# A change to a kernel

A Trainium2 kernel in raw Bass. Each change is traced through the code before it is run; then its result is given, and at the end why.

## The inputs

From the reference program:

~~~python
kernel_name = 'mk_audio_tower_d1_tok_audfeat1024_r4_4cb25a'
~~~

The reference program's inputs, by name, type and shape:

~~~text
x: float32 [32, 375, 256]
L0_tok_Wv: float32 [256, 256]
L0_tok_bv: float32 [256]
L0_tok_Wo: float32 [256, 256]
L0_tok_bo: float32 [256]
L0_tok_decay_w: float32 [32]
L0_attn_wq: float32 [256, 256]
L0_attn_bq: float32 [256]
L0_attn_wk: float32 [256, 256]
L0_attn_bk: float32 [256]
L0_attn_wv: float32 [256, 256]
L0_attn_bv: float32 [256]
L0_attn_wo: float32 [256, 256]
L0_attn_bo: float32 [256]
L0_ffn_router_w: float32 [256, 16]
L0_ffn_wg_r: float32 [16, 256, 64]
L0_ffn_wu_r: float32 [16, 256, 64]
L0_ffn_wd_r: float32 [16, 64, 256]
L0_ffn_wg_s: float32 [2, 256, 128]
L0_ffn_wu_s: float32 [2, 256, 128]
L0_ffn_wd_s: float32 [2, 128, 256]
~~~

## The kernel

This version passes the check below. Parts that the changes do not touch are left out, as marked.

~~~python
from contextlib import ExitStack
import concourse.bass as bass
from concourse import mybir
F32 = mybir.dt.float32
F32R = mybir.dt.float32r
BF16 = mybir.dt.bfloat16
I32 = mybir.dt.int32
U32 = mybir.dt.uint32
ALU = mybir.AluOpType
ACT = mybir.ActivationFunctionType
AX = mybir.AxisListType
P = 128
# ... lines 13 to 56 left out
def attention_phase(nc, sem, sh, front, experts, h2_dram, x_sorted, y_sorted, pages_cleared,
                    x, tok_Wv, tok_bv, tok_Wo, tok_bo, decay_w, wq, bq, wk, bk, wv, bv, wo, bo):
    S, D, NT, T, B = sh.S, sh.D, sh.NT, sh.T, sh.B
# ... lines 60 to 67 left out
    with ExitStack() as ctx:
        def sb(name, shape, dt=F32):
            return ctx.enter_context(nc.sbuf_tensor(name, shape, dt))
        bank = [ctx.enter_context(nc.psum_tensor(f"bank{i}", [P, BANK], F32)) for i in range(8)]
        bank_max, bank_exp = bank[0:3], bank[3:5]
        bank_pv = bank[5]
        bank_dense = bank[6:8]
        ident = sb("ident", [P, P])
        own_row = sb("own_row", [P, 2, P], BF16)
        causal = sb("causal", [P, 2, 4, P], BF16)
# ... lines 78 to 115 left out
        sums = sb("sums", [P, S])
# ... lines 117 to 145 left out
        even_kept = sem("even_kept")
# ... lines 147 to 164 left out
        row = flat1[0:1, 2304:2304 + P + BAND]
# ... lines 166 to 172 left out
        one = resid[0][0:1, 2, 0:1]
# ... lines 174 to 178 left out
        with nc.Block() as block:
# ... lines 180 to 225 left out
            def _(eng):
                eng.memset(row, 0.0).then_inc(row_set, 1)
                eng.memset(ident[:, :], 0.0).then_inc(zeroed, 1)
                eng.memset(causal[:, :, :, :], 0.0).then_inc(zeroed, 1)
                eng.memset(own_row[:, :, :], 0.0).then_inc(zeroed, 1)
# ... lines 231 to 233 left out
                for c in range(2):
                    rows = slice(64 * c, 64 * c + 64)
                    eng.wait_ge(idents, 1 + 4 * c)
                    for h in range(2):
                        eng.affine_select(out=own_row[rows, h, :], in_=own_row[rows, h, :],
                                          compare_op=ALU.not_equal, fill=1.0, base=64 * h, pattern=[[-1, P]],
                                          channel_multiplier=1).then_inc(idents, 1)
                        eng.affine_select(out=causal[rows, h, :, :], in_=causal[rows, h, :, :],
# ... lines 242 to 251 left out
            def _(eng):
# ... lines 253 to 268 left out
                for _ in range(9):
                    eng.matmul(bank[6][:, 0:BANK], own_row[:, 0, :], causal[:, 0, :, :], start=True, stop=True)
# ... lines 271 to 329 left out
        class Step:
            def __init__(self, b, i, first_dense):
# ... lines 332 to 336 left out
                self.attend = 0 <= self.real < B
                self.finish = 0 <= self.real - 1 < B
# ... lines 339 to 342 left out
            def names(b):
                mix, front, maxima, attend, finish = (0 <= b + d < B for d in (3, 2, 1, 0, -1))
                return (["hid0", "hid1"] * front + ["val0"] * maxima
                        + ["nT0", "nT1", "q0", "q1", "k0", "k1"] * front
                        + ["out0", "out1"] * finish + ["conv0", "conv1"] * mix + ["val1"] * maxima)
            def at(self, stage_shift, per, c):
                return (self.b + stage_shift) * per + c + self.i * (2 * per)
# ... lines 350 to 375 left out
        MAX_UNITS = [(0, (0, 1, 2, 3)), (1, (0, 1)), (1, (2, 3)), (2, (0,)), (2, (1,)), (2, (2,)), (2, (3,))]
        EXP_UNITS = [(2, (0, 1, 2, 3)), (1, (0, 1)), (1, (2, 3)), (0, (0,)), (0, (1,)), (0, (2,)), (0, (3,))]
        KEYS_OF = [P, 2 * P, S]
# ... lines 379 to 384 left out
        with nc.Block() as block:
            @block.tensor
            def _(eng):
# ... lines 388 to 415 left out
                                          band[0:kk, 0:n], start=(t == 0), stop=(t == NT - 1),
                                          skip_group_check=True)
                    close(last)
                def by_token(st, name, tiles, lhs, rhs):
                    ps = open_bank(st, name)
                    for n, t in enumerate(tiles):
                        tok = slice(t * P, t * P + T[t])
                        last = split_rows(ps, ps[0:T[t], n * D:(n + 1) * D],
                                          [([lhs[0][:, k, tok], lhs[1][:, k, tok]],
                                            [rhs[0][:, k, :], rhs[1][:, k, :]]) for k in range(2)], n == 0)
                    close(last)
                def hid_rows(st, n):
                    if n == 0:
                        eng.wait_ge(dense_read, st.read_before("conv1"))
                    by_token(st, f"hid{n}", [(0, 1), (2,)][n], mixed, w_mix)
                def normed_T(st, j):
                    ps = open_bank(st, f"nT{j}")
                    if j == 0:
                        eng.wait_ge(normed_done, st.at(2, NT, NT))
                    for t in range(NT):
                        last = eng.transpose(ps[:, t * P:t * P + T[t]], normed[0:T[t], t, j * P:(j + 1) * P],
                                             ident[0:T[t], 0:T[t]])
                    close(last)
                def query_key(st, name, j, w):
                    ps = open_bank(st, f"{name}{j}")
                    if name == "q" and j == 0:
                        par, k = st.product("nT1")
                        eng.wait_ge(dense_read, k + 1)
                    src = nT[st.b % 2]
                    close(split_product(ps[:, 0:S], [([w[0][:, k, j * P:(j + 1) * P], w[1][:, k, j * P:(j + 1) * P]],
                                                      [src[0][:, k, :], src[1][:, k, :]]) for k in range(2)]))
                def values(st, n):
                    by_token(st, f"val{n}", [(0, 1), (2,)][n], nT[(st.b + 1) % 2], w_v)
                def out_rows_(st, n):
                    if n == 0:
                        eng.wait_ge(attn_done, st.at(-1, 2, 2))
                    by_token(st, f"out{n}", [(0, 1), (2,)][n], attnT, w_o)
                def open_max(st, g, u):
                    n = g * UNITS + u
                    if u == 0 and g % 2 == 0:
                        eng.wait_ge(rows_loaded[(st.b + 1) % 2][g // 2], st.turn(1, 208, 208))
                    if not (st.b + 1 == 0 and isinstance(st.i, int) and n < 3):
                        eng.wait_ge(max_taken, st.at(1, GROUPS * UNITS, n + 1 - units_since_same_bank(n)))
                def scores_for_max(st, g, u, m):
                    ps = max_bank(g * UNITS + u)
                    t, heads = MAX_UNITS[u]
                    q, k = q_rows[(st.b + 1) % 2], k_rows[(st.b + 1) % 2]
                    w = KEYS_OF[t]
                    rows, slot = slice(64 * (g % 2), 64 * (g % 2) + 64), 4 * (g // 2) + heads[m]
                    last = eng.matmul(ps[0:T[t], m * w:(m + 1) * w], q[rows, slot, t * P:t * P + T[t]],
                                      k[rows, slot, 0:w], start=False, stop=(m == len(heads) - 1),
                                      skip_group_check=True)
                    if m == len(heads) - 1:
                        last.then_inc(max_scores, 1)
                def hide_later_keys(g, u):
                    ps = max_bank(g * UNITS + u)
                    t, heads = MAX_UNITS[u]
                    w, d, m = KEYS_OF[t], T[t], len(heads)
                    rows = slice(64 * (g % 2), 64 * (g % 2) + 64)
                    for h in (1, 0):
                        part, first = min(64, d - 64 * h), 64 * h
                        dst = ps[0:d, 0:m * w].rearrange("q (m w) -> q m w", w=w)[:, :, t * P + first:t * P + d]
                        group = slice(rows.start, rows.start + part)
                        eng.matmul(dst, own_row[group, h, 0:d], causal[group, h, 0:m, first:d],
                                   start=(h == 1), stop=False, skip_group_check=True)
                def open_exp(st, g, u):
                    n = g * UNITS + u
                    if u == 0 and g % 2 == 0:
                        eng.wait_ge(max_loaded[st.b % 2][g // 2], st.turn(0, 64, 64))
                    if not (st.b == 0 and isinstance(st.i, int) and n < 2):
                        eng.wait_ge(exp_done, st.at(0, GROUPS * UNITS, n - 1))
                def scores_for_exp(st, g, u, m):
                    ps = bank_exp[(g * UNITS + u) % 2]
                    t, heads = EXP_UNITS[u]
                    q, k = q_rows[st.b % 2], k_rows[st.b % 2]
                    w = CUT[t]
                    c, slot = 1 - g % 2, 4 * (g // 2) + heads[m]
                    last = eng.matmul(ps[0:T[t], m * w:(m + 1) * w],
                                      k[64 * c:64 * c + 64, slot, t * P:t * P + T[t]],
                                      q[64 * c:64 * c + 64, slot, t * P:S],
# ... lines 496 to 501 stand in the diff
                        hide_later_keys(g, u)
                    if st.attend:
                        open_exp(st, g, u)
# ... lines 505 to 510 stand in the diff
                    par = (st.b + shift) % 2
                    e = 1 - g % 2
                    if g == 0 and t == 0:
                        eng.wait_ge(dense_read, st.read_before("val1"))
                    if t == 0 and not (st.b + shift == 0 and isinstance(st.i, int) and g == 0):
                        eng.wait_ge(odd_kept if g % 2 else even_kept, st.at(shift, 2, g // 2 + g % 2))
                    if t == 0:
                        eng.wait_ge(probs_masked, st.at(shift, GROUPS * NT, g * NT + NT))
                    kk = T[t]
                    for j in range(4):
                        last = eng.matmul(bank_pv[32 * j:32 * j + 32, t * P:S],
                                          val[par][0:kk, t, 4 * (g // 2) + j, 32 * e:32 * e + 32],
                                          probs[g % 2][0:kk, j, OFF[t]:OFF[t] + CUT[t]],
                                          start=(t == 0), stop=(t == NT - 1),
                                          tile_position=(0, 32 * j), skip_group_check=True)
                    if t == NT - 1:
                        last.then_inc(pv_done, 1)
                def spin(count):
                    for _ in range(count):
                        eng.matmul(bank_pv[:, 0:BANK], own_row[:, 0, :], causal[:, 0, :, :], start=True, stop=True)
                def step(st):
                    opening = isinstance(st.i, int)
                    for n in range(GROUPS * UNITS):
                        g, u = divmod(n, UNITS)
# ... lines 535 to 541 stand in the diff
                        if u == 4:
                            for t in range(NT):
                                if g == 0 and st.finish:
                                    products_with_values(st, 3, -1, t)
                                if g > 0 and st.attend:
                                    products_with_values(st, g - 1, 0, t)
                        if n == 7 and st.maxima:
                            values(st, 0)
                        if n == 9 and st.front:
                            normed_T(st, 0)
                            normed_T(st, 1)
                        if n in (13, 15) and st.front:
                            query_key(st, "q", (13, 15).index(n), w_q)
# ... lines 555 to 560 stand in the diff
                            conv(st, (24, 27).index(n))
# ... lines 562 to 568 stand in the diff
            @block.scalar
            def _(eng):
                def take_hi(st, name, dst, rows=P, bias=None):
                    par, k = st.product(name)
                    eng.wait_ge(dense_done, k + 1)
                    src = bank_dense[par][0:rows, 0:S]
                    if bias is None:
                        ins = eng.activation(dst, src, ACT.Copy)
                    else:
                        ins = eng.activation(dst, src, ACT.Identity, bias=bias)
                    ins.then_inc(dense_hi, 1)
                def normalise(st):
                    eng.wait_ge(shift_done, st.at(2, 1, 1))
                    for t in range(NT):
                        eng.activation(normed[0:T[t], t, :], hid[st.b % 2][0:T[t], t, :], ACT.Identity,
                                       bias=shift_by[0:T[t], t:t + 1], scale=rstd[0:T[t], t:t + 1])\
                            .then_inc(normed_done, 1)
                def keep(st, g, shift):
                    half, e = g // 2, 1 - g % 2
                    if not (isinstance(st.i, int) and st.b + shift == 0 and half == 0):
                        eng.wait_ge(joined, st.at(shift, 2, half))
                    eng.wait_ge(pv_done, st.at(shift, GROUPS, g + 1))
                    eng.activation(sum_of[e][:, :], bank_pv[:, 0:S], ACT.Copy, scale=strip_half[:, 1 - e:2 - e])
                    eng.activation(attn_of[e][:, :], bank_pv[:, 0:S], ACT.Copy, scale=strip_half[:, e:e + 1])\
                        .then_inc(odd_kept if e else even_kept, 1)
                def exps(st, g, u):
                    n = g * UNITS + u
                    if u == 0 and not (isinstance(st.i, int) and st.b == 0 and g < 2):
                        eng.wait_ge(pv_done, st.at(0, GROUPS, g - 1))
                    if isinstance(st.i, int) and st.b == 0 and (g, u) == (1, 0):
                        eng.wait_ge(w_o_split, 1)
                    eng.wait_ge(exp_scores, st.at(0, GROUPS * UNITS, n + 1))
                    t, heads = EXP_UNITS[u]
                    w = CUT[t]
                    first = heads[0]
                    eng.activation(probs[g % 2][0:T[t], first:first + len(heads), OFF[t]:OFF[t] + w],
                                   bank_exp[n % 2][0:T[t], 0:len(heads) * w].rearrange("k (m w) -> k m w", w=w),
                                   ACT.Exp).then_inc(exp_done, 1)
                def clear_pages(st, rows):
                    cleared = rows.rearrange("r d -> (r d)").rearrange("(b p a c) -> b p a c", b=B, p=P, a=2)
                    eng.dma_start(cleared[st.b + 2 * st.i],
                                  zeros[:, :].rearrange("p (a c) -> p a c", a=1).broadcast_to([P, 2, FILL]))\
                        .then_inc(pages_cleared, 16)
                def first_key_rows(st, half):
                    if half == 0:
                        _, k = st.product("k1")
                        eng.wait_ge(dense_read, k + 1)
                        eng.wait_ge(rows_cleared, 2)
                    for c in range(2):
                        for n, part in enumerate((0, 1, 0)):
                            eng.dma_start(k_rows[0][ROWS[c] + 16 * n:ROWS[c] + 16 * n + 16, 4 * half:4 * half + 4, :]
                                          .bitcast(F32),
                                          k_flat[part][64 * half:64 * half + 64, c, :].bitcast(F32)
                                          ).then_inc(rows_loaded[0][half], 16)
                def step(st):
                    opens = isinstance(st.i, int) and st.b == -2
                    for n in range(GROUPS * UNITS):
                        g, u = divmod(n, UNITS)
                        if opens and n in (20, 27):
                            first_key_rows(st, (20, 27).index(n))
                        if st.attend:
                            exps(st, g, u)
                        if n == 14 and st.attend:
                            clear_pages(st, x_sorted)
                        if n == 16 and st.attend:
                            clear_pages(st, y_sorted)
                        if n == 5 and st.finish:
                            keep(st, 3, -1)
                        if n == 7 and st.front:
                            normalise(st)
                        if st.front and n in (9, 10):
                            take_hi(st, f"nT{n - 9}", nT[st.b % 2][0][:, n - 9, :])
                        if n in (11, 18) and st.attend:
                            keep(st, (11, 18).index(n), 0)
                        if st.front and n == 13:
                            if not (isinstance(st.i, int) and st.b == -2):
                                for h in range(2):
                                    eng.wait_ge(rows_loaded[(st.b + 1) % 2][h], st.turn(1, 208, 208))
                        if st.front and n in (13, 15):
                            j = (13, 15).index(n)
# ... lines 649 to 655 left out
                        if n == 25 and st.attend:
# ... lines 657 to 659 left out
            def _(eng):
# ... lines 661 to 663 left out
                def take_lo(st, name, dst, hi, rows=P, bias=None):
                    par, k = st.product(name)
                    eng.wait_ge(dense_hi, st.hi_at + [m for m in HI if m in st.dense].index(name) + 1)
                    src = bank_dense[par][0:rows, 0:S]
# ... lines 668 to 673 left out
                def maxima(st, g, u):
                    n = g * UNITS + u
                    eng.wait_ge(max_scores, st.at(1, GROUPS * UNITS, n + 1))
                    t, heads = MAX_UNITS[u]
                    hf, e = g // 2, g % 2
                    w = KEYS_OF[t]
# ... lines 680 to 735 left out
                def gather_sums(st, half, shift, piece):
# ... lines 737 to 740 left out
                    else:
                        if piece == 1:
                            eng.wait_ge(sums_ready, st.at(shift, 2, half + 1))
                        cols = slice((piece - 1) * (S // 4), piece * (S // 4))
                        eng.reciprocal(recip[:, cols], sums[:, cols]).then_inc(recip_done, 1)
                def step(st):
                    for n in range(GROUPS * UNITS):
                        g, u = divmod(n, UNITS)
                        if st.finish and n == 25:
# ... lines 750 to 754 left out
                        if st.finish and n == 21:
# ... lines 756 to 762 left out
                        if n == 4 and st.attend:
# ... lines 764 to 769 left out
                        if st.finish and n in HALF_1_AT:
# ... lines 771 to 778 left out
                        if st.attend and n in HALF_0_AT:
# ... lines 780 to 797 left out
            def _(eng):
# ... lines 799 to 816 left out
                def normalise(st, half, shift):
                    if shift == 0:
                        if st.finish:
# ... lines 820 to 831 left out
                def join(st, half, shift):
# ... lines 833 to 835 left out
                    eng.wait_ge(even_kept, st.at(shift, 2, half + 1))
# ... lines 837 to 840 left out
                def residual(st):
                    par = (st.b + 1) % 2
                    eng.wait_ge(dense_read, st.read_before("hid1"))
                    if st.finish:
# ... lines 845 to 855 left out
                def step(st):
# ... lines 857 to 860 left out
                    for g in range(GROUPS):
                        if st.attend:
                            for t in reversed(range(NT)):
                                mask(st, g, t)
                        if g == 0 and st.finish:
                            join(st, 1, -1)
                        if g == 1 and st.finish:
                            normalise(st, 1, -1)
                        if g == 1 and st.attend:
# ... lines 870 to 872 left out
                    if st.attend:
# ... lines 874 to 876 left out
            def _(eng):
# ... lines 878 to 890 left out
                def rows(st, half, name):
# ... lines 892 to 898 left out
                    if st.attend and name == "q":
# ... lines 900 to 906 left out
                    if name == "q":
                        at, slots = MAX_ROW, slice(4 * half, 4 * half + 4)
# ... lines 909 to 935 left out
                def step(st):
                    if st.attend:
# ... lines 938 to 940 left out
                    if st.front:
                        rows(st, 0, "q")
                        if not opening(st):
                            rows(st, 0, "k")
                    if st.maxima:
                        max_rows(st, 0, 1)
                    if st.finish:
# ... lines 948 to 950 left out
                    if st.front:
                        rows(st, 1, "q")
                        if not opening(st):
                            rows(st, 1, "k")
# ... lines 955 to 966 left out
    def at(self, shift, per=1, c=0):
        return (self.b + shift) * per + c + self.i * (self.unroll * per)
    def turn(self, shift, ring, per, c=0):
        return ((self.b + shift) // ring) * per + c + self.i * (self.unroll // ring * per)
def routing_phase(nc, sem, sh, experts, routed, base, h2_dram, x_sorted, route_dram, page_dram):
# ... lines 972 to 983 left out
    def group_rows(rows):
        whole = rows[0:FULL * TILES * P, :].rearrange("(g p t) f -> g p t f", p=P, t=TILES)
        rest = rows[FULL * TILES * P:, :].rearrange("(p t) f -> p t f", t=REST)
# ... lines 987 to 993 left out
    with ExitStack() as ctx:
        def sb(name, shape, dt=F32):
            return ctx.enter_context(nc.sbuf_tensor(name, shape, dt))
        bank = [ctx.enter_context(nc.psum_tensor(f"rbank{i}", [P, BANK], F32)) for i in range(8)]
# ... lines 998 to 1002 left out
        earlier = sb("earlier", [P, P], BF16)
# ... lines 1004 to 1103 left out
        with nc.Block() as block:
            @block.tensor
            def _(eng):
# ... lines 1107 to 1123 left out
                def split_product(out, w, c, st, shift):
                    n = tiles(st, shift) * P
                    rows = nT_of[(st.b + shift) % 2]
                    terms = [(i, j, k) for k in range(2) for i, j in ((0, 0), (0, 1), (1, 0))]
                    for m, (i, j, k) in enumerate(terms):
                        last = eng.matmul(out[:, 0:n], w[i][:, k, c, :], rows[j][:, k, 0:n],
# ... lines 1130 to 1247 left out
            def _(eng):
# ... lines 1249 to 1286 left out
                def result(st, half):
# ... lines 1288 to 1291 left out
                    rows = rows_of(st, -1, 2 * half, 2).rearrange("p t d -> p (t d)")
                    last = eng.tensor_tensor(rows, bank_y[half][:, 0:2 * D], rows, ALU.add)
# ... lines 1294 to 1609 left out
def pages_phase(nc, sem, sh, routed, base, x_sorted, y_sorted, route_dram, page_dram, out_rows):
# ... lines 1611 to 1616 left out
    RING = 4
# ... lines 1618 to 1622 left out
    def page_rows(rows):
        return rows.rearrange("(q a p) d -> q p a d", a=4, p=P)
    def batch_rows(rows):
        whole = rows[0:(BATCHES - 1) * 2 * P, :].rearrange("(g p h t) f -> g h p (t f)", p=P, h=2, t=2)
        rest = rows[(BATCHES - 1) * 2 * P:, :].rearrange("(p t) f -> p (t f)", t=2)
# ... lines 1628 to 1634 left out
    with ExitStack() as ctx:
        def sb(name, shape, dt=F32):
            return ctx.enter_context(nc.sbuf_tensor(name, shape, dt))
        bank = [ctx.enter_context(nc.psum_tensor(f"pbank{i}", [P, BANK], F32)) for i in range(8)]
# ... lines 1639 to 1679 left out
        with nc.Block() as block:
            @block.tensor
            def _(eng):
# ... lines 1683 to 1692 left out
                def transposes(st):
                    rows = x_rows[(st.b + 2) % RING]
                    eng.wait_ge(x_loaded[(st.b + 2) % RING], st.turn(2, RING, 16, 16))
                    for h in range(2):
                        if not st.before(2, 1):
                            eng.wait_ge(xT_done, st.at(2, 2, h - 1))
                        for n in range(2):
                            for k in range(2):
                                last = eng.transpose(bank_T[h][:, k * 2 * P + n * P:k * 2 * P + (n + 1) * P],
                                                     rows[:, 2 * h + n, k * P:(k + 1) * P], ident[:, :])
# ... lines 1703 to 1904 left out
def audio_tower(nc, x, tok_Wv, tok_bv, tok_Wo, tok_bo, decay_w, wq, bq, wk, bk, wv, bv, wo, bo,
# ... lines 1906 to 1915 left out
    with ExitStack() as ctx:
# ... lines 1917 to 1922 left out
        with ExitStack() as first_use:
            front = [[first_use.enter_context(nc.sbuf_tensor(f"{name}_{part}", [P, 2, sh.S], F32R))
# ... lines 1925 to 1952 left out
~~~

## The check

Each version is built for the chip and then run in the instruction-level simulator with its race detector on. The run must end, and the outputs must be finite and agree with the reference within bounds. A version can fail by a data race, a semaphore race, a deadlock, NaN or inf, wrong values, a read of memory that it has not written, or a refusal by the build. The simulator fills memory that was never written with NaN and refuses most reads of bytes that still belong to an earlier tile.

## Change 1, to the kernel above

~~~diff
--- before.py
+++ after.py
@@ -496,6 +496,10 @@
                                       start=(m == 0), stop=(m == len(heads) - 1), skip_group_check=True)
                     if m == len(heads) - 1:
                         last.then_inc(exp_scores, 1)
+                def spin_beside(g, width):
+                    rows = slice(64 - 64 * (g % 2), 128 - 64 * (g % 2))
+                    eng.matmul(bank_pv[:, 0:width], own_row[rows, 0, :],
+                               causal[rows, 0, :, :].rearrange("p h k -> p (h k)")[:, 0:width], start=True, stop=True)
                 def scores(st, g, u):
                     if st.maxima:
                         open_max(st, g, u)
@@ -505,6 +509,8 @@
                     for m in range(4):
                         if st.maxima and m < len(MAX_UNITS[u][1]):
                             scores_for_max(st, g, u, m)
+                            if not st.attend:
+                                spin_beside(g, KEYS_OF[MAX_UNITS[u][0]])
                         if st.attend and m < len(EXP_UNITS[u][1]):
                             scores_for_exp(st, g, u, m)
                 def products_with_values(st, g, shift, t):
@@ -535,7 +541,7 @@
                         if opening and st.b == -2 and n == 9:
                             spin(12)
                         if opening and st.b in (-1, 0) and n == 6:
-                            spin(6)
+                            spin(8)
                         scores(st, g, u)
                         if n in (1, 2) and st.front:
                             hid_rows(st, n - 1)
@@ -555,6 +561,8 @@
                         if n == 17 and st.front:
                             query_key(st, "k", 0, w_k)
                             query_key(st, "k", 1, w_k)
+                        if n == 20 and st.finish and not st.attend:
+                            spin(40)
                         if n in (20, 22) and st.finish:
                             out_rows_(st, (20, 22).index(n))
                         if n in (24, 27) and st.mix:
@@ -562,7 +570,7 @@
                         if n == 27 and st.maxima:
                             values(st, 1)
                     if opening and st.b == -2:
-                        spin(38)
+                        spin(58)
                     if opening and st.b == 0:
                         eng.wait_ge(w_o_split, 1)
                 run_steps(eng, step)
~~~

### Trace

1. Hunks in order.
 - Hunk 1 defines `spin_beside(g, width)`, a K=64 matmul into `bank_pv` (bank 5) from `own_row` and `causal` on the half of the partitions opposite to group g.
 - Hunk 2 calls it after each `scores_for_max` when `st.maxima` and not `st.attend`.
 - Hunk 3 changes `spin(6)` to `spin(8)` at n == 6 of opening steps b = -1 and 0.
 - Hunk 4 adds `spin(40)` at n == 20 when `st.finish and not st.attend`, in front of `out_rows_`.
 - Hunk 5 changes `spin(38)` to `spin(58)` at the end of opening step b = -2. No hunk adds a semaphore.

2. Operands of `spin_beside`. For g even, rows are 64..127; for g odd, 0..63. `own_row[rows, 0, :]` is [64, 128] BF16. `causal[rows, 0, :, :]` is [64, 4, 128], flattened to 512 columns and cut to `width`, which is 128, 256 or S. The conv and score code puts S columns in a single bank, so S is at most 512. Both operands start on the same partition, and the output covers 128 partitions of one bank. Both tensors are memset and selected in the earlier block, and the existing `spin` already reads them. The operands are legal.

3. When does hunk 2 run? `attend = 0 <= real < B`, and maxima needs 0 <= real+1 < B, so only real = -1 qualifies. Has anyone used bank 5 for real data by then? `products_with_values` needs attend or finish, and `keep` needs the same. At real = -1 both are false, so nothing reads bank 5. The outputs are discarded.

4. Row tiles in bank 5 during that step: could two `spin_beside` on opposite halves overlap at the g = 0 to g = 1 turn? The last one of g = 0 uses rows 64..127. Next come the `hide_later_keys` and score matmuls of g = 1, on rows 64..127 too, then a spin on rows 0..63. The same-half matmuls stand between the two spins, and the Trainium skill says matmuls start and complete in program order. Its warning about different row tiles in one bank concerns concurrent ones. A small residue of doubt stays, no more.

5. Hunk 3. At b = -1 bank 5 has no reader. At b = 0, attend is true and finish false (real-1 = -1). The first real product is for g-1 = 0 at n = 11 (g = 1, u = 4). The spins at n = 6 precede it on TensorE, and its t == 0 matmuls carry `start=True` over columns 0:S of each 32-partition strip, which clears the bits and overwrites. No `keep` has run yet. Two more spins change nothing.

6. Hunk 5. Real = -2 holds no bank 5 data either; 58 spins only lengthen the queue.

7. Hunk 4. The condition `0 <= real-1 < B` with real outside 0..B-1 gives real = B, the very last step. There mix, front, maxima and attend are all false. TensorE's list for that step:
 - n = 0..3: `scores` emits nothing.
 - n = 4 (g = 0, u = 4): `products_with_values(st, 3, -1, t)` for t = 0, 1, 2. The waits are `odd_kept` at `st.at(-1, 2, 2)` and `probs_masked`, both before the matmuls. The last matmul does `then_inc(pv_done, 1)`.
 - n = 5..19: `hid_rows`, `values`, `normed_T` and `query_key` are gated by front or maxima, so nothing is emitted.
 - n = 20: `spin(40)`, then `out_rows_(st, 0)`.

8. Who reads what the n = 4 products wrote? ScalarE at n == 5 with `st.finish` runs `keep(st, 3, -1)`: `eng.wait_ge(pv_done, st.at(shift, GROUPS, g + 1))`, then two `activation` reads of `bank_pv[:, 0:S]`, the second incrementing `even_kept` (g = 3 gives e = 0). So the reads can begin only after the last product completes.

9. Is there a wait on TensorE between that product and the first spin that implies these reads are done? The `odd_kept if g % 2 else even_kept` wait inside `products_with_values` precedes the products; whichever semaphore it names, its count cannot cover the keep of the product being made. The next candidate is `eng.wait_ge(attn_done, st.at(-1, 2, 2))` in `out_rows_`, which would follow from join and normalise and hence from the keep. It is emitted after `spin(40)`, because the new `if` stands above the `if n in (20, 22) and st.finish` line. `spin` itself has only matmuls. Nothing separates them.

10. Concretely: the last PV matmul ends and pv_done rises; TensorE starts at once on `eng.matmul(bank_pv[:, 0:BANK], ..., start=True)`, 512 columns over all partitions. ScalarE starts the two copies of the same bank. The write overlaps the reads on all quadrants. The skill calls a TensorE write against a ScalarE read of one bank and quadrant a collision. The sums and attention of group 3 of the last batch could also be replaced by spin products, but the unordered access is met first.

11. Weighing: hunks 1, 2, 3 and 5 touch bank 5 only while it is dead. Hunk 4 is unordered against `keep(st, 3, -1)` on every schedule, and the spins follow the products with nothing between. Wrong values are a consequence that ranks second. The forecast is a data race on `bank_pv` in the closing step.

Verdict before the run: it fails with a data race (chance of passing: 4 in 100).

### Result

The version failed with a data race.

~~~text
PsumBankConflict: PSUM bank conflict (core 0): PE WRITE(bank5) and the earlier PE WRITE(bank5) both use PSUM bank 5, partitions 0-31, and nothing orders them: the earlier instruction is PE instruction #217 and engine PE is only synchronized with PE instructions through #200. PSUM collision: two Tensor Engine matmuls from different row tiles (stationary operands at SBUF partitions 64 and 0, tiling mode 64x128) write the same PSUM bank quadrant (partitions 0-127 and 0-127) without ordering. The PE array runs different row tiles of one tiling mode concurrently; on trn2 this is NRT error 1004 (PSUM_COLLISION) at 4 or more fp32 columns per matmul and silently wrong sums at 1-2 columns.
Prior Instruction I-458 :  PE Matmult out=[dt.float32@bank5_set:[[512, 128], [1, 376]]] in=[dt.bfloat16@causal_set+65536:[[1024, 64], [1, 376]], dt.bfloat16@own_row_set+16384:[[256, 64], [1, 128]]] start_tensor_calc=True stop_tensor_calc=True tile_size=(64, 128) tile_position=(64, 0) 
Current Instruction I-463 :  PE Matmult out=[dt.float32@bank5_set:[[512, 128], [1, 128]]] in=[dt.bfloat16@causal_set:[[1024, 64], [1, 128]], dt.bfloat16@own_row_set:[[256, 64], [1, 128]]] start_tensor_calc=True stop_tensor_calc=True tile_size=(64, 128) tile_position=(0, 0) 
~~~

## Trying a fix

The message sets two TensorE writes of bank 5 against each other: I-458, 376 columns at row tile 64, and I-463, 128 columns at row tile 0. These are `spin_beside` for g = 0, u = 6 and for g = 1, u = 0. Hunk 1 flips `rows` with g but always writes `bank_pv`. The earlier write is PE #217, and TensorE is synchronized only through #200; step 4 took queue order as enough. The two tiles need separate banks. At real = -1 banks 3 and 4 are idle, and the first exp scores (g = 0) use rows 64..127, so `bank_exp[0]` suits the even groups and `bank_pv` the odd ones. The second slip is that of steps 9 and 10: `spin(40)` needs the `even_kept` count of `keep(st, 3, -1)` first.

~~~diff
--- before.py
+++ after.py
@@ -499,5 +499,6 @@
                 def spin_beside(g, width):
                     rows = slice(64 - 64 * (g % 2), 128 - 64 * (g % 2))
-                    eng.matmul(bank_pv[:, 0:width], own_row[rows, 0, :],
+                    ps = bank_pv if g % 2 else bank_exp[0]
+                    eng.matmul(ps[:, 0:width], own_row[rows, 0, :],
                                causal[rows, 0, :, :].rearrange("p h k -> p (h k)")[:, 0:width], start=True, stop=True)
                 def scores(st, g, u):
@@ -563,4 +564,5 @@
                             query_key(st, "k", 1, w_k)
                         if n == 20 and st.finish and not st.attend:
+                            eng.wait_ge(even_kept, st.at(-1, 2, 2))
                             spin(40)
                         if n in (20, 22) and st.finish:
~~~

Bank 3 gets only row tile 64 until waits on `exp_done` stand before the odd groups' scores, and bank 5 gets only row tile 0 among the 64-row matmuls. Real exp scores start with `start=(m == 0)`, so spin values are overwritten. The new wait asks for the count that `join` also awaits, and `keep` depends on nothing TensorE issues later, so no deadlock should follow. The risk left is a left-out use of bank 3 or a conflict between tiling modes. Chance of passing: 88 in 100.

The patched version passed the check.

The run confirms that the reported pair is gone with the even groups' spins in bank 3; it was not run on a chip. That bank 3 is otherwise idle in that step rests in part on `max_bank`, whose lines are left out. The patch cures the fault and keeps all of the change. It gives up only the overlap of `spin(40)` with `keep(st, 3, -1)`. No run tested the `even_kept` wait alone, so its need rests on the printed code. Placing `spin(40)` behind the `attn_done` wait in `out_rows_` would probably do as well, but the lines that raise `attn_done` are left out.

## Why change 1 failed

The PSUM page of the Trainium skill gives the rule: different row tiles may not write one bank at once, and software must order them. Program order alone does not. Before the change bank 5 had no 64-row filler; `spin` reads all 128 partitions.

Chip harm by this pair is unclear and not run: the `hide_later_keys` and score matmuls, on the earlier spin's row tile, stand between the two, and matmuls start in program order.

The trace in hindsight. Right outcome by a wrong cause: the trace blamed `spin(40)` against `keep(st, 3, -1)`; the message names two spins in bank 5.

Step 4 found the exact pair and dropped it: "A small residue of doubt stays, no more".

Step 11 is false where it clears hunk 2 because bank 5 is dead and places the race in the closing step: two writes of discarded results still need an order between row tiles, and the reported pair comes in the step before any attend, far ahead of the closing step.

The `spin(40)` hazard of steps 9 and 10 does follow from the printed code, though no run reported it. The patched version does not have it: `eng.wait_ge(even_kept, st.at(-1, 2, 2))` stands before `spin(40)`.

To carry over. When matmuls from different row tiles of one tiling mode write the same PSUM bank and 32-partition quadrant, check that a wait on completion or an explicit drain orders them, or give them different banks or quadrants, even if the results are discarded; matmul program order is not enough.
